# A change to a kernel

A Trainium2 kernel in raw Bass. Each change is traced through the code before it is run; then its result is given, and at the end why.

## The inputs

From the reference program:

~~~python
kernel_name = 'mk_conv_attn_hybrid_d2_conv_nchw1024_r4_29b6e8'
~~~

The reference program's inputs, by name, type and shape:

~~~text
x: float32 [16, 256, 14, 14]
L0_conv_w1: float32 [64, 256, 1, 1]
L0_conv_b1: float32 [64]
L0_conv_g1: float32 [64]
L0_conv_be1: float32 [64]
L0_conv_w2: float32 [64, 64, 3, 3]
L0_conv_b2: float32 [64]
L0_conv_g2: float32 [64]
L0_conv_be2: float32 [64]
L0_conv_w3: float32 [256, 64, 1, 1]
L0_conv_b3: float32 [256]
L0_conv_g3: float32 [256]
L0_conv_be3: float32 [256]
L0_conv_residual_scale: float32 [1]
L1_attn_w_qkv: float32 [256, 768]
L1_attn_w_out: float32 [256, 256]
L1_attn_b_out: float32 [256]
L1_ffn_gate_w: float32 [256, 8]
L1_ffn_gate_b: float32 [8]
L1_ffn_w1: float32 [8, 256, 1024]
L1_ffn_b1: float32 [8, 1024]
L1_ffn_w2: float32 [8, 1024, 256]
L1_ffn_b2: float32 [8, 256]
~~~

## The kernel

This version passes the check below. Parts that the changes do not touch are left out, as marked.

~~~python
from contextlib import ExitStack
import concourse.bass as bass
from concourse import mybir
F32 = mybir.dt.float32
I32 = mybir.dt.int32
FR = mybir.dt.float32r
U32 = mybir.dt.uint32
ALU = mybir.AluOpType
ACT = mybir.ActivationFunctionType
X = mybir.AxisListType.X
B, C, HW, SIDE = 16, 256, 196, 14
TOKENS = B * HW
MID = 64
HALF = HW // 2
TILES = B * 2
CHUNKS = 8
CW = 2 * HW
HEADS, DH = 16, 16
E, FF = 8, 1024
BN_EPS = LN_EPS = 1e-5
COLS = -(-TOKENS // 128)
NONE = E * COLS
ROW = C + E
SLOTS = (2 * TOKENS - E) // 128 + E
# ... lines 25 to 29 left out
EARLY = 4
LAG = {"in": 0, "norm": 1, "qkv": 2, "soft": 3, "ctx": 4, "out": 5, "norm2": 6}
STEPS = {
    "in": {"vec": ["mix0", "mix1"], "act": ["relu0", "relu1", "keep"], "pe": ["turn"]},
    "norm": {"vec": ["stat0", "stat1", "agg0", "agg1"], "act": ["norm0", "norm1", "xT"], "pe": ["xT"], "pool": ["bias"]},
# ... lines 35 to 41 left out
    "route": {"vec": ["bias", "max", "sub", "sum", "rec", "prob", "top0", "top1", "top2", "top3",
                      "at0", "at1", "at2", "at3", "den", "atf", "denr", "one1", "one2", "both", "run0", "comb",
                      "run1", "scale", "run2", "run3", "pos", "pos1", "pos2", "slot1", "slot2", "slots",
# ... lines 45 to 48 left out
SLOTS_A = B + 9
HOT_LAG = 11
POOL_HALVES = 14
RING = 6
# ... lines 53 to 55 left out
def moe_block(nc, x, w1t, w2t, w3t, norms, res_scale, wqkv, wout, bout, gate_w, gate_b, ew1, ew2, eb, out):
    split_w = nc.dram_tensor("split_weights", [E, 128, 2, 2 * UW], F32, kind="Internal").ap()
    norm_rows = nc.dram_tensor("normalised_rows", [TOKENS + 128, ROW], F32, kind="Internal").ap()
    ctx = ExitStack()
    with ctx:
        def sb(name, shape, dt=F32):
            return ctx.enter_context(nc.sbuf_tensor(name, shape, dt))
        def sem(name):
            return ctx.enter_context(nc.semaphore(name))
        img = sb("img", [128, B, 4 * HW])
        vecs = sb("vecs", [128, 3, 3, 2])
        bst = sb("bst", [128, 2, CHUNKS, 6])
# ... lines 68 to 70 left out
        coef = sb("coef", [128, 3, 2, 2])
        wq = sb("wq", [128, 2, 3 * C])
        wo = sb("wo", [128, 2, C])
        bo2 = sb("bo2", [HALF, 2, C])
        gw = sb("gw", [128, 2, E])
        gb = sb("gb", [HALF, 4, E])
        ident = sb("ident", [128, 128])
        ones = sb("ones", [HALF, 128])
        upper = sb("upper", [HALF, HALF])
        heads = sb("heads", [128, 128])
        iotf = sb("iotf", [128, NONE])
        expert_id = sb("expert_id", [HALF, 4, E])
# ... lines 83 to 96 stand in the diff
        top = sb("top", [HALF, 4, 8])
        topi = sb("topi", [HALF, 4, 8], U32)
        topf = sb("topf", [HALF, 4, 2])
        run = sb("run", [HALF, 2, 5, E])
        slot = sb("slot", [HALF, 3, 2, 4], I32)
        place = sb("place", [HALF, 2, 2, 2, 4])
        hot_row = sb("hot_row", [HALF, 4, 128], FR)
        hot_col = sb("hot_col", [HALF, 4, NONE], FR)
# ... lines 105 to 118 left out
        wset = sb("wset", [128, 2 * WSET], FR)
        bset = sb("bset", [128, 2 * BSET])
        xr = sb("xr", [128, 2, ROW])
        ids = sb("ids", [128, 4, 1], U32)
        ids_add = sb("ids_add", [128, 2, 1], U32)
        wsel = sb("wsel", [128, E])
        meta = sb("meta", [128, 2])
        raw = [wset[:, a * 3 * UW:a * 3 * UW + UW].bitcast(F32) for a in range(2)]
# ... lines 127 to 141 stand in the diff
            ek = mem("ek", [128, 2, 2, HW])
            vT = mem("vT", [128, 3, 2, HW])
            ekt = mem("ekt", [HALF, 2, 2, C])
            cT = mem("cT", [128, 2, 2, 128])
            pr = mem("pr", [128, 2, 2, C])
            xT2 = mem("xT2", [128, 2, 2, HW])
        xrTh = sb("xrTh", [128, 2, C], FR)
        xrTl = sb("xrTl", [128, 2, C], FR)
        hb = sb("hb", [128, 2, FF])
        hTh = sb("hTh", [128, 2, FF], FR)
        hTl = sb("hTl", [128, 2, FF], FR)
# ... lines 153 to 155 left out
        ps = ctx.enter_context(nc.psum_tensor("ps", [128, 8, 512], F32))
        psT, psX, psQ, psK, psV = (ps[:, n, :] for n in range(5))
        psE, psC, psL = ps[:, 5, :], ps[:, 6, :], ps[:, 7, :]
        s_x = [sem(f"x_loaded{q}") for q in range(4)]
        s_w1 = sem("conv1_weights_loaded")
        s_wc = sem("conv_weights_loaded")
        s_wa = sem("attention_weights_loaded")
        s_const = sem("constants_built")
        s_conv = sem("conv_products")
# ... lines 165 to 170 stand in the diff
        s_hrow = sem("one_hot_rows")
        s_hcol = sem("one_hot_columns")
        s_tmm = sem("table_products")
        s_tadd = sem("table_added")
        s_ids = sem("row_numbers_picked")
        s_kept = sem("row_numbers_kept")
        s_res = sem("residual_written")
        s_padw = sem("padding_written")
# ... lines 179 to 181 left out
        s_hi = sem("leading_part_made")
        s_lo = sem("rest_made")
# ... lines 184 to 202 left out
        ps_chunk = lambda c, n=128: ps[0:n, c, 0:CW]
        block = ctx.enter_context(nc.Block())
# ... lines 205 to 228 left out
        def _(sp):
            for q in range(4):
                for k in range(2):
                    sp.dma_start(img[:, 4 * q:4 * q + 4, k * HW:(k + 1) * HW],
                                 x[4 * q:4 * q + 4, k * 128:(k + 1) * 128, :].rearrange("b p n -> p b n")
                                 ).then_inc(s_x[q], 16)
                if q == 0:
                    for m in range(2):
# ... lines 237 to 246 stand in the diff
                    sp.wait_ge(s_lo, u - 1)
                src = ew1[u // 2] if u % 2 == 0 else ew2[u // 2]
                sp.dma_start(raw[u % 2].rearrange("p (k f) -> p k f", k=2 if u % 2 == 0 else 8),
                             src.rearrange("(k p) f -> p k f", p=128)).then_inc(s_raw[u % 2], 16)
            def store_parts(u):
                sp.wait_ge(s_hi, u + 1)
                sp.wait_ge(s_lo, u + 1)
                sp.dma_start(split_w[u // 2, :, u % 2, :],
# ... lines 255 to 257 left out
            sp.dma_start(wq[:, :, :], wqkv.rearrange("(k p) n -> p k n", p=128)).then_inc(s_wa, 16)
            sp.dma_start(wo[:, :, :], wout.rearrange("(k p) n -> p k n", p=128)).then_inc(s_wa, 16)
            sp.dma_start(gw[:, :, :], gate_w.rearrange("(k p) n -> p k n", p=128)).then_inc(s_wa, 16)
            for j in range(2):
                sp.dma_start(bo2[:, j, :], bout.rearrange("(a n) -> a n", a=1).to_broadcast([HALF, C])).then_inc(s_wa, 16)
            for j in range(4):
                sp.dma_start(gb[:, j, :], gate_b.rearrange("(a n) -> a n", a=1).to_broadcast([HALF, E])).then_inc(s_wa, 16)
            def load_part(e, n):
                p, w = e % 2, WSET // WPARTS
                if n or e:
                    sp.wait_ge(s_w, LOAD_E * e + 16 * n)
                if n < WPARTS:
                    sp.dma_start(wset[:, p * WSET + n * w:p * WSET + (n + 1) * w].bitcast(F32),
                                 split_w[e].rearrange("p m n -> p (m n)")[:, n * w:(n + 1) * w]).then_inc(s_w, 16)
                else:
                    sp.dma_start(bset[:, p * BSET:(p + 1) * BSET],
                                 eb[e:e + 1, :].to_broadcast([128, BSET])).then_inc(s_w, 16)
# ... lines 275 to 277 left out
            sp.wait_ge(s_const, NCONST)
            sp.dma_start(norm_rows[TOKENS:TOKENS + 128, :], padrow[:, :]).then_inc(s_padw, 16)
            sp.dma_start(out[TOKENS:TOKENS + 128, :], padrow[:, 0:C]).then_inc(s_padw, 16)
# ... lines 281 to 284 left out
            for u in range(EARLY):
                split_step(u)
            for n in range(SLOTS_A):
                if n + EARLY < UNITS:
                    split_step(n + EARLY)
                i = n - LAG["out"]
                if 0 <= i < B:
                    wait_for(sp, "out", "vec", "add", i)
                    sp.dma_start(out[i * HW:(i + 1) * HW, :].rearrange("(j p) d -> p j d", p=HALF),
                                 img[0:HALF, i, 0:2 * C].rearrange("p (j d) -> p j d", j=2)).then_inc(s_res, 16)
                if n > ROUTE_LAG and n % 2:
                    g = (n - ROUTE_LAG) // 2
                    wait_for(sp, "route", "vec", "scale", g)
                    wait_for(sp, "norm2", "act", "norm1", 2 * g + 1)
                    at = (2 * g) % RING
                    sp.dma_start(norm_rows[2 * g * HW:(2 * g + 2) * HW, :].rearrange("(j p) d -> p j d", p=HALF),
                                 rows[:, at:at + 2, :, :].rearrange("p i j d -> p (i j) d")
                                 ).then_inc(s_rows[g % (RING // 2)], 16)
                if n == UNITS - EARLY:
                    for a in range(2):
                        sp.wait_ge(s_split[a], 16 * UNITS // 2)
                if UNITS - EARLY <= n <= UNITS - EARLY + WPARTS:
                    load_part(0, n - UNITS + EARLY)
            load_expert(1)
            sp.wait_ge(s_tab, TAB_STEPS)
            ends = [sp.value_load(last_tile[0:1, e - 2:e - 1], min_val=1, max_val=SLOTS) for e in range(2, E)]
            for e in range(2, E):
                sp.wait_ge(s_y1, ends[e - 2])
                load_expert(e)
        @block.gpsimd
        def _(pool):
            count = [0]
            def built(ins):
# ... lines 318 to 325 stand in the diff
            built(pool.memset(lt[:, :, :], 1.0))
            built(pool.iota(tokid_i[:, :], pattern=[[HALF, TILES]], base=1, channel_multiplier=1))
            built(pool.iota(iot, pattern=[[1, NONE]], base=0, channel_multiplier=0))
            built(pool.affine_select(out=ident[:, :], in_=ident[:, :], compare_op=ALU.not_equal, fill=1.0,
                                     base=0, pattern=[[-1, 128]], channel_multiplier=1))
            built(pool.affine_select(out=upper[:, :], in_=upper[:, :], compare_op=ALU.is_gt, fill=0.0,
                                     base=0, pattern=[[1, HALF]], channel_multiplier=-1))
            hv = heads[:, :].rearrange("p (h d) -> p h d", d=DH)
            built(pool.affine_select(out=hv, in_=hv, compare_op=ALU.is_ge, fill=0.0,
                                     base=0, pattern=[[-DH, 8], [0, DH]], channel_multiplier=1))
            built(pool.affine_select(out=hv, in_=hv, compare_op=ALU.is_ge, fill=0.0,
                                     base=DH - 1, pattern=[[DH, 8], [0, DH]], channel_multiplier=-1))
            built(pool.affine_select(out=lt[:, :, :], in_=lt[:, :, :], compare_op=ALU.is_ge, fill=0.0,
                                     base=0, pattern=[[1, E], [-1, E]], channel_multiplier=0))
            built(pool.iota(cnti[:, :], pattern=[[0, E]], base=TOKENS + 1, channel_multiplier=1))
            built(pool.tensor_copy(spare[:, :], cnti[:, 0:1]))
            built(pool.tensor_copy(tokid[:, :], tokid_i[:, :]))
            built(pool.tensor_copy(iotf[:, :], iot))
            built(pool.memset(table[:, :], 0.0))
            for j in range(4):
                built(pool.tensor_copy(expert_id[:, j, :], iot[0:HALF, 0:E]))
            for j in range(4):
                built(pool.tensor_scalar(expert_row[:, j, :], expert_id[:, j, :], float(128 * COLS), None, ALU.mult))
            assert count[0] == NCONST
            def split_rest(u):
# ... lines 351 to 357 stand in the diff
                t = img[0:HALF, i, 0:2 * C]
                pool.tensor_tensor(t, t, bo2[:, :, :].rearrange("p j d -> p (j d)"), ALU.add).then_inc(S["norm"]["pool"], 1)
            def soft_q(i):
                p = i % 2
                wait_for(pool, "soft", "vec", "qrec", i)
                wait_for(pool, "ctx", "pe", "ctx", i - 2)
                pool.tensor_tensor(qn[:, p, :].rearrange("p (g d) -> p g d", d=DH),
                                   qe[:, p, :].rearrange("p (g d) -> p g d", d=DH),
                                   qr[:, p, 2, :].unsqueeze(2).to_broadcast([HALF, 2 * HEADS, DH]),
                                   ALU.mult).then_inc(S["soft"]["pool"], 1)
            pool.wait_ge(s_wa, 9 * 16)
            for n in range(SLOTS_A):
                if 0 <= n - HOT_LAG < POOL_HALVES:
                    hot_cols(pool, n - HOT_LAG)
                if 0 <= n - LAG["norm"] < B:
                    norm_bias(n - LAG["norm"])
                if 0 <= n - LAG["soft"] < B:
                    soft_q(n - LAG["soft"])
                if n + EARLY < UNITS:
                    split_rest(n + EARLY)
            pool.wait_ge(s_res, 16 * B)
            for a in range(RING // 2):
                pool.wait_ge(s_rows[a], 16 * len(range(a, B // 2, RING // 2)))
# ... lines 381 to 408 left out
            for m in range(SLOTS - 4, SLOTS + 2):
                pool_slot(m, m % 4)
            pool.wait_ge(s_add, 16 * SLOTS)
        @block.scalar
        def _(act):
            def split_leading(u):
                a = u % 2
                act.wait_ge(s_raw[a], 16 * (u // 2 + 1))
# ... lines 417 to 435 stand in the diff
            act.activation(rs[:, 4:5], rs[:, 3:4], ACT.Ln).then_inc(s_sp, 1)
            for u in range(2, 4):
# ... lines 438 to 445 stand in the diff
                    act.copy(img[:, 2 * c:2 * c + 2, (2 + h) * HW:(3 + h) * HW],
                             ps_chunk((2 * c + h) % 8).rearrange("p (b n) -> p b n", b=2)).then_inc(s_ca, 1)
            def in_relu(i):
                p = i % 2
                for k in range(2):
                    wait_for(act, "in", "vec", f"mix{k}", i)
                    act.activation(tc[:, p, k, :], tc[:, p, k, :], ACT.Relu,
                                   bias=coef[:, 2, 1, k:k + 1]).then_inc(S["in"]["act"], 1)
            def in_keep(i):
                wait_for(act, "in", "pe", "turn", i)
                act.copy(img[0:HALF, i, 0:2 * C], psT[0:HALF, :]).then_inc(S["in"]["act"], 1)
            def normalise(stage, which, i, n, out):
                act.wait_ge(S["root"]["vec"], n * len(STEPS["root"]["vec"]))
                for j in range(2):
                    act.activation(out[j], img[0:HALF, i, j * C:(j + 1) * C], ACT.Identity,
                                   scale=sm[:, n % 2, 1, which, j:j + 1],
                                   bias=sm[:, n % 2, 3, which, j:j + 1]).then_inc(S[stage]["act"], 1)
# ... lines 463 to 465 left out
            def norm2_norm(i, n):
                if i >= RING:
                    g = (i - RING) // 2
                    act.wait_ge(s_rows[g % (RING // 2)], 16 * (g // (RING // 2) + 1))
                normalise("norm2", 1, i, n, [rows[:, i % RING, j, 0:C] for j in range(2)])
            def norm_xT(i):
                wait_for(act, "norm", "pe", "xT", i)
                wait_for(act, "qkv", "pe", "k", i - 2)
                act.copy(xT[:, i % 2, :, :].rearrange("p k n -> p (k n)"), psX[:, 0:CW]).then_inc(S["norm"]["act"], 1)
            def soft_v(i):
                wait_for(act, "qkv", "pe", "v", i)
                wait_for(act, "out", "pe", "out", i - 3)
                act.copy(vT[:, i % 3, :, :].rearrange("p k n -> p (k n)"), psV[:, 0:CW]).then_inc(S["soft"]["act"], 1)
            def soft_exps(i):
# ... lines 480 to 482 left out
                for h in range(2):
                    act.activation(ek[:, p, h, :], psK[:, h * HW:(h + 1) * HW], ACT.Exp, bias=kx[:, p, 1, h:h + 1],
                                   accum_out=kx[:, p, 2, h:h + 1]).then_inc(S["soft"]["act"], 1)
                wait_for(act, "soft", "vec", "qsub", i)
                act.activation(qe[:, p, :], qe[:, p, :], ACT.Exp, scale=float(DH) ** -0.5).then_inc(S["soft"]["act"], 1)
            def soft_kT(i):
# ... lines 489 to 491 left out
                act.copy(ekt[:, p, :, :].rearrange("p j d -> p (j d)"), psE[0:HALF, :]).then_inc(S["soft"]["act"], 1)
            def ctx_proj(i):
                wait_for(act, "ctx", "pe", "proj", i)
                wait_for(act, "out", "pe", "out", i - 2)
                act.copy(pr[:, i % 2, :, :].rearrange("p k d -> p (k d)"), psE[:, :]).then_inc(S["ctx"]["act"], 1)
            def norm2_xT(i):
                wait_for(act, "norm2", "pe", "xT", i)
                wait_for(act, "norm2", "pe", "logits", i - 2)
                act.copy(xT2[:, i % 2, :, :].rearrange("p k n -> p (k n)"), psL[:, 0:CW]).then_inc(S["norm2"]["act"], 1)
# ... lines 501 to 503 left out
            for n in range(SLOTS_A):
                for stage, do in (("soft", soft_v), ("soft", soft_exps), ("in", in_relu),
                                  ("norm", lambda i: norm_norm(i, n)), ("norm2", lambda i: norm2_norm(i, n)),
                                  ("soft", soft_kT), ("in", in_keep), ("ctx", ctx_proj)):
                    if 0 <= n - LAG[stage] < B:
                        do(n - LAG[stage])
                if n >= ROUTE_LAG and n % 2 == 0 and (n - ROUTE_LAG) // 2 < B // 2:
                    route_exp((n - ROUTE_LAG) // 2)
                for stage, do in (("norm", norm_xT), ("norm2", norm2_xT)):
                    if 0 <= n - LAG[stage] < B:
                        do(n - LAG[stage])
                if n + EARLY < UNITS:
                    split_leading(n + EARLY)
            act.activation(rs[:, 2:3], rs[:, 1:2], ACT.Gelu)
            act.wait_ge(s_tab, TAB_STEPS)
            def pick_ids(i, r):
                column = act.value_load(tbi[0:1, 1, bass.ds(i, 1)], min_val=0, max_val=NONE)
                act.copy(ids[:, r % 4, :], table_ids[:, bass.ds(column, 1)]).then_inc(s_ids, 1)
            def keep_ids(i, r):
# ... lines 523 to 525 left out
                act.copy(ids_add[:, r % 2, :], ids[:, r % 4, :]).then_inc(s_kept, 1)
            def turned(i, p):
                act.wait_ge(s_eT, i + 1)
                act.copy(xrTh[:, p, :], ps[:, 0, 0:C]).then_inc(s_xhi, 1)
# ... lines 530 to 534 left out
            def turned_hidden(i, p):
                for h in range(2):
                    act.wait_ge(s_hT, 2 * i + h + 1)
                    act.copy(hTh[:, p, h * 512:(h + 1) * 512], ps[:, 3 + h, :]).then_inc(s_hhi, 1)
# ... lines 539 to 560 left out
                act_slot(m, m % 4)
        @block.tensor
        def _(pe):
            pe.wait_ge(s_w1, 32)
            for c in range(CHUNKS):
                if c % 2 == 0:
                    pe.wait_ge(s_x[c // 2], 32)
                for k in range(2):
                    last = pe.matmul(ps_chunk(c), w1s[:, k, :], img[:, 2 * c:2 * c + 2, k * HW:(k + 1) * HW],
# ... lines 570 to 592 stand in the diff
            def in_turn(i):
                p = i % 2
                wait_for(pe, "in", "act", "relu1", i)
                wait_for(pe, "in", "act", "keep", i - 1)
                if i > HOT_LAG:
                    pe.wait_ge(s_tadd, i - HOT_LAG)
                for j in range(2):
                    for k in range(2):
                        last = pe.transpose(psT[0:HALF, j * C + k * 128:j * C + (k + 1) * 128],
                                            tc[:, p, k, j * HALF:(j + 1) * HALF], ident[:, :])
                last.then_inc(S["in"]["pe"], 1)
            def norm_xT(i):
# ... lines 605 to 607 left out
                for k in range(2):
                    for j in range(2):
                        last = pe.transpose(psX[:, k * HW + j * HALF:k * HW + (j + 1) * HALF],
                                            xh[:, p, j, k * 128:(k + 1) * 128], ident[0:HALF, 0:HALF])
                last.then_inc(S["norm"]["pe"], 1)
            def qkv_q(i):
# ... lines 614 to 616 left out
                for j in range(2):
                    for k in range(2):
                        last = pe.matmul(psQ[0:HALF, j * C:(j + 1) * C], xT[:, p, k, j * HALF:(j + 1) * HALF],
                                         wq[:, k, 0:C], start=(k == 0), stop=(k == 1))
                last.then_inc(S["qkv"]["pe"], 1)
            def qkv_kv(i, dst, off, free):
# ... lines 623 to 625 left out
                for h in range(2):
                    for k in range(2):
                        last = pe.matmul(dst[:, h * HW:(h + 1) * HW], wq[:, k, off + h * 128:off + (h + 1) * 128],
                                         xT[:, p, k, :], start=(k == 0), stop=(k == 1))
                last.then_inc(S["qkv"]["pe"], 1)
            def soft_kT(i):
# ... lines 632 to 634 left out
                for j in range(2):
                    for h in range(2):
                        last = pe.transpose(psE[0:HALF, j * C + h * 128:j * C + (h + 1) * 128],
                                            ek[:, p, h, j * HALF:(j + 1) * HALF], ident[:, :])
                last.then_inc(S["soft"]["pe"], 1)
            def ctx_ctx(i):
# ... lines 641 to 644 left out
                for h in range(2):
                    for j in range(2):
                        last = pe.matmul(psC[:, h * 128:(h + 1) * 128], ekt[:, p, j, h * 128:(h + 1) * 128],
                                         qn[:, p, j * C + h * 128:j * C + (h + 1) * 128], start=(j == 0), stop=(j == 1))
                last.then_inc(S["ctx"]["pe"], 1)
            def ctx_proj(i):
                p = i % 2
                wait_for(pe, "ctx", "vec", "ctx1", i)
                wait_for(pe, "soft", "act", "kT", min(i + 1, B - 1))
                for h in range(2):
                    last = pe.matmul(psE[:, h * C:(h + 1) * C], cT[:, p, h, :], wo[:, h, :], start=True, stop=True)
                last.then_inc(S["ctx"]["pe"], 1)
            def out_out(i):
                wait_for(pe, "ctx", "act", "proj", i)
                for j in range(2):
                    for h in range(2):
                        last = pe.matmul(psC[0:HALF, j * C:(j + 1) * C], vT[:, i % 3, h, j * HALF:(j + 1) * HALF],
                                         pr[:, i % 2, h, :], start=(h == 0), stop=(h == 1))
                last.then_inc(S["out"]["pe"], 1)
            def norm2_xT(i):
                wait_for(pe, "norm2", "act", "norm1", i)
                wait_for(pe, "norm2", "act", "xT", i - 1)
                if i % 2 == 0:
                    wait_for(pe, "route", "vec", "bias", i // 2 - 1)
                for k in range(2):
                    for j in range(2):
                        last = pe.transpose(psL[:, k * HW + j * HALF:k * HW + (j + 1) * HALF],
                                            rows[:, i % RING, j, k * 128:(k + 1) * 128], ident[0:HALF, 0:HALF])
                last.then_inc(S["norm2"]["pe"], 1)
            def norm2_logits(i):
                wait_for(pe, "norm2", "act", "xT", i)
                wait_for(pe, "route", "vec", "bias", i // 2 - 1)
                for j in range(2):
                    at = CW + ((i % 2) * 2 + j) * E
                    for k in range(2):
                        last = pe.matmul(psL[0:HALF, at:at + E], xT2[:, i % 2, k, j * HALF:(j + 1) * HALF],
                                         gw[:, k, :], start=(k == 0), stop=(k == 1))
                last.then_inc(S["norm2"]["pe"], 1)
            def route_rank(g):
                wait_for(pe, "route", "vec", "run3", g)
                wait_for(pe, "norm2", "act", "xT", min(2 * g + 3, B - 1))
                pe.matmul(psL[0:HALF, CW + 32:CW + 64], upper[:, :], rt[:, 4].rearrange("p t e -> p (t e)"),
                          start=True, stop=False)
                pe.matmul(psL[0:HALF, CW + 32:CW + 64], ones[:, 0:HALF],
                          run[:, g % 2, 0:4, :].rearrange("p t e -> p (t e)"),
                          start=False, stop=True).then_inc(S["route"]["pe"], 1)
            def table_half(q):
                wait_for(pe, "in", "act", "keep", min(q + HOT_LAG, B - 1))
                if q:
                    pe.wait_ge(s_tadd, q)
                for t in range(4):
                    pe.wait_ge(s_hrow, 4 * q + t + 1)
                    pe.wait_ge(s_hcol, 4 * q + t + 1)
                    last = pe.matmul(psT[:, 0:NONE], hot_row[:, t, :], hot_col[:, t, :], start=(t == 0), stop=(t == 3))
                last.then_inc(s_tmm, 1)
            for n in range(SLOTS_A + 3):
                if n > HOT_LAG:
                    table_half(n - HOT_LAG - 1)
                if n == SLOTS_A - 1:
                    wait_for(pe, "route", "vec", "run3", B // 2 - 1)
                    pe.matmul(psX[:, 0:E], ones[:, :], run[:, (B // 2) % 2, 0, :], start=True, stop=True).then_inc(s_cntp, 1)
                for stage, do in (("out", out_out), ("qkv", lambda i: qkv_kv(i, psV, 2 * C, "v"))):
                    if 0 <= n - LAG[stage] < B:
# ... lines 708 to 710 left out
                for stage, lag, do in (("norm2", 1, norm2_logits), ("ctx", 0, ctx_ctx), ("soft", 0, soft_kT),
# ... lines 712 to 714 left out
                    if 0 <= n - LAG[stage] - lag < B:
                        do(n - LAG[stage] - lag)
            def x_turn(i, p, late):
# ... lines 718 to 720 left out
                for k in range(2):
                    last = pe.transpose(ps[:, 0, k * 128:(k + 1) * 128], xr[:, p, k * 128:(k + 1) * 128], ident[:, :])
                last.then_inc(s_eT, 1)
            def products(dst, hi, lo, parts, column, to_rest, width):
                for k in range(parts):
                    for n, (rows_k, rest) in enumerate(((hi, 0), (hi, to_rest), (lo, 0))):
                        last = pe.matmul(dst, rows_k[:, k * 128:(k + 1) * 128], wset[:, bass.ds(column(k) + rest, width)],
                                         start=(k == 0 and n == 0), stop=(k == parts - 1 and n == 2))
                return last
# ... lines 730 to 734 left out
            def hidden(i, p, e):
                off = (e & 1) * WSET
                pe.wait_ge(s_xlo, i + 1)
                for h in range(2):
                    if not isinstance(i, int) or i >= 1:
                        pe.wait_ge(s_hb, 2 * i - 1 + h)
                    products(ps[:, 1 + h, :], xrTh[:, p, :], xrTl[:, p, :], 2,
                             lambda k: off + W1HI + k * FF + h * 512, W1LO - W1HI, 512).then_inc(s_h, 1)
            def h_turn(i, p):
                for h in range(2):
# ... lines 745 to 747 left out
                    for k in range(4):
                        last = pe.transpose(ps[:, 3 + h, k * 128:(k + 1) * 128],
                                            hb[:, p, h * 512 + k * 128:h * 512 + (k + 1) * 128], ident[:, :])
                    last.then_inc(s_hT, 1)
            def expert_out(i, p, e):
# ... lines 753 to 756 left out
                products(ps[:, 5, 0:C], hTh[:, p, :], hTl[:, p, :], 8,
# ... lines 758 to 781 left out
        def _(dve):
            V, I = nc.vector, s_sp
            done = [0]
            def chain(ins):
                ins.then_inc(s_cst, 1)
                done[0] += 1
                dve.wait_ge(s_cst, done[0])
            def coefficients(m, parts, halves, mult=None):
                P, H = slice(0, parts), slice(0, halves)
                for h in range(halves):
                    chain(V.bn_aggr(bmv[P, h, :], bst[P, h, :, :].rearrange("p c s -> p (c s)")))
                mean, var = bmv[P, H, 0], bmv[P, H, 1]
                v, y, t, d = (bn[P, n, H] for n in range(4))
                chain(V.tensor_scalar(v, var, BN_EPS, None, ALU.add))
                chain(V.tensor_scalar(y.bitcast(I32), v.bitcast(I32), 1, -1, ALU.logical_shift_right, ALU.bitwise_xor))
                chain(V.tensor_tensor(d, mean, vecs[P, m, 0, H], ALU.add))
                chain(V.tensor_scalar(y.bitcast(I32), y.bitcast(I32), MAGIC, None, ALU.add))
                for n in range(3):
                    chain(V.tensor_tensor(t, y, y, ALU.mult))
                    chain(V.scalar_tensor_tensor(out=t, in0=t, scalar=-0.5, in1=v, op0=ALU.mult, op1=ALU.mult))
                    chain(V.scalar_tensor_tensor(out=y, in0=t, scalar=1.5, in1=y, op0=ALU.add, op1=ALU.mult))
                V.tensor_tensor(d, vecs[P, m, 0, H], d, ALU.subtract)
                chain(V.tensor_tensor(coef[P, m, 0, H], y, vecs[P, m, 1, H], ALU.mult))
                chain(V.tensor_tensor(d, d, coef[P, m, 0, H], ALU.mult))
                last = V.tensor_tensor(coef[P, m, 1, H], d, vecs[P, m, 2, H], ALU.add)
                if mult is not None:
                    chain(last)
                    last = V.tensor_scalar(coef[P, m, :, :], coef[P, m, :, :], mult, None, ALU.mult)
                last.then_inc(s_fin, 1)
            for c in range(CHUNKS):
                dve.wait_ge(s_conv, c + 1)
# ... lines 813 to 827 stand in the diff
                    chain(V.bn_stats(bst[:, h, c, :], img[:, 2 * c:2 * c + 2, (2 + h) * HW:(3 + h) * HW]))
            dve.wait_ge(s_sp, 4)
            V.scalar_tensor_tensor(out=rs[:, 5:6], in0=rs[:, 0:1], scalar=0.0, in1=rs[:, 4:5], op0=ALU.max,
                                   op1=ALU.add).then_inc(s_sp, 1)
            dve.wait_ge(s_sp, 5)
            coefficients(2, 128, 2, rs[:, 5:6])
            dve.wait_ge(s_fin, 3)
            dve.wait_ge(s_const, NCONST)
# ... lines 836 to 839 left out
            def in_mix(i):
                p = i % 2
                wait_for(dve, "in", "pe", "turn", i - 2)
                for k in range(2):
                    V.scalar_tensor_tensor(out=tc[:, p, k, :], in0=img[:, i, (2 + k) * HW:(3 + k) * HW],
                                           scalar=coef[:, 2, 0, k:k + 1], in1=img[:, i, k * HW:(k + 1) * HW],
                                           op0=ALU.mult, op1=ALU.add).then_inc(S["in"]["vec"], 1)
                    fill()
            def stats(stage, which, i, n):
                p = n % 2
                for j in range(2):
                    V.bn_stats(stt[:, which, p, j, :], img[0:HALF, i, j * C:(j + 1) * C]).then_inc(S[stage]["vec"], 1)
# ... lines 852 to 857 left out
            def inverse_roots(n, lo, hi):
# ... lines 859 to 861 left out
                W, q = slice(lo, hi), n % 2
                v, y, t, m = (sm[:, q, a, W, :] for a in range(4))
                if n >= 3:
                    wait_for(dve, "norm", "act", "norm1", min(n - 3, B - 1))
# ... lines 866 to 887 left out
            def soft_maxes(i):
                p = i % 2
                wait_for(dve, "qkv", "pe", "k", i)
                V.tensor_reduce(kx[:, p, 0, :], psK[:, 0:CW].rearrange("p (h n) -> p h n", h=2), X,
# ... lines 892 to 901 left out
                V.tensor_tensor(qe[:, p, :].rearrange("p (g d) -> p g d", d=DH), q,
                                qr[:, p, 0, :].unsqueeze(2).to_broadcast([HALF, 2 * HEADS, DH]),
                                ALU.subtract).then_inc(S["soft"]["vec"], 1)
# ... lines 905 to 923 left out
            def out_add(i):
                wait_for(dve, "out", "pe", "out", i)
                wait_for(dve, "norm", "pool", "bias", i)
# ... lines 927 to 929 left out
            def over(v, k=E):
                return v.unsqueeze(2).to_broadcast([HALF, 4, k])
# ... lines 932 to 939 left out
            def route_choose(g):
                v = rv[:, g % 2]
                wait_for(dve, "norm2", "pe", "logits", 2 * g + 1)
                sig = step("bias", g)
                V.tensor_tensor(L, psL[0:HALF, CW:CW + 32].rearrange("p (t e) -> p t e", e=E), gb[:, :, :],
                                ALU.add).then_inc(*sig)
                yield
                sig = step("max", g, "bias")
# ... lines 948 to 950 left out
                V.tensor_tensor(L, L, over(v[:, 0, :]), ALU.subtract).then_inc(*sig)
            def route_top(g):
# ... lines 953 to 967 left out
                for t in range(4):
                    sig = step(f"at{t}", g, "top3" if t == 0 else None)
# ... lines 970 to 988 left out
                def run_step(t, reads):
                    sig = step(f"run{t}", g, reads)
                    dst = run[:, g % 2, t + 1, :] if t < 3 else run[:, (g + 1) % 2, 0, :]
                    V.tensor_tensor(dst, run[:, g % 2, t, :], both[:, t, :], ALU.add).then_inc(*sig)
# ... lines 993 to 997 left out
                rw = rows[:, (2 * g) % RING:(2 * g) % RING + 2, :, :].rearrange("p i j r -> p (i j) r")
                sig = step("scale", g, "comb")
                V.tensor_tensor(rw[:, :, C:ROW], comb, over(v[:, 4, :]), ALU.mult).then_inc(*sig)
# ... lines 1001 to 1004 left out
            def route_slots(g):
                v = rv[:, g % 2]
                wait_for(dve, "route", "pe", "rank", g)
                wait_for(dve, "norm2", "pe", "logits", min(2 * g + 3, B - 1))
                sig = step("pos", g)
                V.tensor_tensor(pos, psL[0:HALF, CW + 32:CW + 64].rearrange("p (t e) -> p t e", e=E),
                                expert_row[:, :, :], ALU.add).then_inc(*sig)
                yield
                for k, one in enumerate((one1, one2)):
# ... lines 1014 to 1041 left out
            def tile_table():
# ... lines 1043 to 1052 left out
                link(V.tensor_tensor(big[:, 0, 0:E, :], lt[:, :, :], ntl[:, 0, :].unsqueeze(1).to_broadcast([128, E, E]), ALU.mult))
# ... lines 1054 to 1061 left out
                link(V.tensor_tensor(big[:, 0], iotf[:, 0:64].unsqueeze(2).to_broadcast([128, 64, E]),
                                     ntl[:, 1, :].unsqueeze(1).to_broadcast([128, 64, E]), ALU.is_ge))
# ... lines 1064 to 1068 left out
                link(V.tensor_tensor(big[:, 1], big[:, 0], ntl[:, 0, :].unsqueeze(1).to_broadcast([128, 64, E]), ALU.mult))
# ... lines 1070 to 1074 left out
                link(V.tensor_tensor(tb[:, 3, :], iotf[:, 0:64], tb[:, 2, :], ALU.subtract))
# ... lines 1076 to 1098 left out
                for n in range(1, 6):
                    src = t5[:, 1:N4, n] if n < 4 else t5[:, 2:N4 + 1, n - 4]
                    link(V.scalar_tensor_tensor(out=packed[:, n % 2, 1:N4], in0=src, scalar=float(8 ** n),
# ... lines 1102 to 1107 left out
                link(V.tensor_tensor(is_expert, tb[:, 4, :].unsqueeze(2).to_broadcast([128, 64, E]),
                                     iotf[:, 0:E].unsqueeze(1).to_broadcast([128, 64, E]), ALU.is_equal))
                yield
                dve.wait_ge(s_tab, tab[0])
            for n in range(SLOTS_A):
                i = {stage: n - LAG[stage] for stage in LAG}
                on = {stage: 0 <= i[stage] < B for stage in LAG}
                g = (n - ROUTE_LAG) // 2
                pair = 0 <= g < B // 2
# ... lines 1117 to 1155 left out
                if 0 <= n - HOT_LAG < B:
# ... lines 1157 to 1159 left out
            for q in range(SLOTS_A - HOT_LAG - 1, B):
# ... lines 1161 to 1166 left out
            dve.wait_ge(s_tadd, B)
# ... lines 1168 to 1172 left out
            def turned_hidden(i, p):
                for h in range(2):
                    dve.wait_ge(s_hhi, 2 * i + h + 1)
                    part = slice(h * 512, (h + 1) * 512)
                    V.tensor_tensor(hTl[:, p, part], ps[:, 3 + h, :], hTh[:, p, part].bitcast(F32),
                                    ALU.subtract).then_inc(s_hlo, 1)
            def turned(i, p, e):
                dve.wait_ge(s_w, e * LOAD_E + LOAD_E)
                dve.wait_ge(s_xhi, i + 1)
                V.tensor_tensor(xrTl[:, p, :], ps[:, 0, 0:C], xrTh[:, p, :].bitcast(F32), ALU.subtract).then_inc(s_xlo, 1)
# ... lines 1183 to 1187 left out
            def bias_hidden(i, p, e):
                off = (e & 1) * BSET
                for h in range(2):
                    dve.wait_ge(s_h, 2 * i + h + 1)
                    V.tensor_tensor(hb[:, p, h * 512:(h + 1) * 512], ps[:, 1 + h, :],
                                    bset[:, bass.ds(off + h * 512, 512)], ALU.add).then_inc(s_hb, 1)
            def finish(i, p, e):
                off = (e & 1) * BSET
                dve.wait_ge(s_yp, i + 1)
                V.tensor_tensor(yb[:, p, :], ps[:, 5, 0:C], bset[:, bass.ds(off + FF, C)], ALU.add).then_inc(s_y1, 1)
# ... lines 1198 to 1202 left out
            def keep_row_ends(i, p, late):
# ... lines 1204 to 1208 left out
                V.tensor_tensor(wsel[:, :], xr[:, p, C:ROW],
# ... lines 1210 to 1225 left out
                    finish(m - 2, p, before)
                if not st or m < SLOTS:
                    keep_row_ends(m, p, late)
            for m in range(4):
                vec_slot(m, m % 2)
            with dve.Fori(1, SLOTS // 4) as g:
                of = experts_of(g)
                for q in range(4):
# ... lines 1234 to 1240 stand in the diff
MAGIC = 0x5F3759DF + 1
TAB_STEPS = 26
_NAMES = ["x", "w1t", "w2t", "w3t", "norms", "res_scale", "wqkv", "wout", "bout", "gate_w", "gate_b", "ew1", "ew2", "eb"]
def kernel(x, L0_conv_w1, L0_conv_b1, L0_conv_g1, L0_conv_be1, L0_conv_w2, L0_conv_b2, L0_conv_g2, L0_conv_be2,
           L0_conv_w3, L0_conv_b3, L0_conv_g3, L0_conv_be3, L0_conv_residual_scale, L1_attn_w_qkv, L1_attn_w_out,
           L1_attn_b_out, L1_ffn_gate_w, L1_ffn_gate_b, L1_ffn_w1, L1_ffn_b1, L1_ffn_w2, L1_ffn_b2):
    import numpy as np
    import concourse.bacc as bacc
    from concourse.bass_utils import run_bass_kernel_spmd
    vectors = [[L0_conv_b1, L0_conv_g1, L0_conv_be1], [L0_conv_b2, L0_conv_g2, L0_conv_be2],
               [L0_conv_b3, L0_conv_g3, L0_conv_be3]]
# ... lines 1252 to 1259 stand in the diff
        np.asarray(x).reshape(B, C, HW),
        np.asarray(L0_conv_w1).reshape(MID, C).T,
        np.asarray(L0_conv_w2).transpose(2, 3, 1, 0),
        np.asarray(L0_conv_w3).reshape(C, MID).T, norms,
        L0_conv_residual_scale, L1_attn_w_qkv, L1_attn_w_out, L1_attn_b_out,
        L1_ffn_gate_w, L1_ffn_gate_b, L1_ffn_w1, L1_ffn_w2,
        np.concatenate([np.asarray(L1_ffn_b1), np.asarray(L1_ffn_b2)], axis=1),
    ]
    nc = bacc.Bacc("TRN2", target_bir_lowering=False, num_devices=1)
    arrays, args = {}, []
    for name, value in zip(_NAMES, values):
        a = np.ascontiguousarray(value)
        arrays[f"in_{name}"] = a
        args.append(nc.dram_tensor(f"in_{name}", a.shape, mybir.dt.from_np(a.dtype), kind="ExternalInput").ap())
    args.append(nc.dram_tensor("out_0", (TOKENS + 128, C), F32, kind="ExternalOutput").ap())
    moe_block(nc, *args)
    r = run_bass_kernel_spmd(nc, [arrays], core_ids=[0])
    tokens = np.asarray(r.results[0]["out_0"])[:TOKENS]
    return np.ascontiguousarray(tokens.reshape(B, HW, C).transpose(0, 2, 1)).reshape(B, C, SIDE, SIDE)
~~~

## The check

Each version is built for the chip and then run in the instruction-level simulator with its race detector on. The run must end, and the outputs must be finite and agree with the reference within bounds. A version can fail by a data race, a semaphore race, a deadlock, NaN or inf, wrong values, a read of memory that it has not written, or a refusal by the build. The simulator fills memory that was never written with NaN and refuses most reads of bytes that still belong to an earlier tile.

## Change 1, to the kernel above

~~~diff
--- before.py
+++ after.py
@@ -83,14 +83,12 @@
         expert_row = sb("expert_row", [HALF, 4, E])
         tokid_i = sb("tokid_i", [HALF, TILES], I32)
         tokid = sb("tokid", [HALF, TILES])
-        tc = sb("tc", [128, 2, 2, HW])
         xT = sb("xT", [128, 2, 2, HW])
         stt = sb("stt", [HALF, 2, 2, 2, 6])
         mv = sb("mv", [HALF, 2, 2, 2, 2])
         sm = sb("sm", [HALF, 2, 4, 2, 2])
         qr = sb("qr", [HALF, 2, 3, 2 * HEADS])
         kx = sb("kx", [128, 2, 4, 2])
-        rows = sb("rows", [HALF, RING, 2, ROW])
         lg = sb("lg", [HALF, 2, 4, E])
         rt = sb("rt", [HALF, 12, 4, E])
         rv = sb("rv", [HALF, 2, 8, 4])
@@ -127,15 +125,24 @@
         part_hi = [wset[:, a * 3 * UW + UW:a * 3 * UW + 2 * UW] for a in range(2)]
         part_lo = [wset[:, a * 3 * UW + 2 * UW:(a + 1) * 3 * UW] for a in range(2)]
         with ExitStack() as scope:
-            pad = scope.enter_context(nc.sbuf_tensor("pad", [128, B * 256], F32))
-            mid2 = scope.enter_context(nc.sbuf_tensor("mid2", [MID, TOKENS], F32))
-            w1s = scope.enter_context(nc.sbuf_tensor("w1s", [128, 2, 128], F32))
-            w2s = scope.enter_context(nc.sbuf_tensor("w2s", [128, 6, MID], F32))
-            w3s = scope.enter_context(nc.sbuf_tensor("w3s", [MID, C], F32))
+            def mem(name, shape, dt=F32):
+                return scope.enter_context(nc.sbuf_tensor(name, shape, dt))
+            pad = mem("pad", [128, B * 256], FR)
+            mid2 = mem("mid2", [128, TOKENS], FR)
+            relu = mem("relu", [128, 2, CW])
+            w1s = mem("w1s", [128, 2, 128])
+            w2s = mem("w2s", [128, 9, MID])
+            w2h = mem("w2h", [128, 9, 2, MID], FR)
+            w2l = mem("w2l", [128, 9, 2, MID], FR)
+            w3s = mem("w3s", [128, C])
+            w3h = mem("w3h", [128, C], FR)
+            w3l = mem("w3l", [128, C], FR)
             padrow = scope.enter_context(nc.sbuf_tensor("padrow", [128, ROW], F32))
         with ExitStack() as scope:
             def mem(name, shape):
                 return scope.enter_context(nc.sbuf_tensor(name, shape, F32))
+            rows = mem("rows", [HALF, RING, 2, ROW])
+            tc = mem("tc", [128, 2, 2, HW])
             xh = mem("xh", [HALF, 2, 2, C])
             qe = mem("qe", [HALF, 2, 2 * C])
             qn = mem("qn", [HALF, 2, 2 * C])
@@ -165,6 +172,10 @@
         s_cst = sem("conv_stats")
         s_fin = sem("conv_coefficients")
         s_ca = sem("conv_applied")
+        s_wh = sem("conv_weights_leading")
+        s_wl = sem("conv_weights_rest")
+        s_ph = sem("conv_input_leading")
+        s_pl = sem("conv_input_rest")
         s_sp = sem("softplus_steps")
         S = {st: {en: sem(f"{st}_steps_of_{en}") for en in STEPS[st]} for st in STEPS}
         s_rows = [sem(f"normalised_rows_written{a}") for a in range(RING // 2)]
@@ -237,10 +248,10 @@
                         sp.dma_start(w1s[:, :, m * MID:(m + 1) * MID],
                                      w1t.rearrange("(k p) m -> p k m", p=128)).then_inc(s_w1, 16)
             sp.dma_start(vecs[:, :, :, :], norms).then_inc(s_wc, 16)
-            sp.dma_start(w2s[0:64, 0:3, :], w2t[0].rearrange("d i o -> i d o")).then_inc(s_wc, 16)
-            sp.dma_start(w2s[64:128, 0:3, :], w2t[1].rearrange("d i o -> i d o")).then_inc(s_wc, 16)
-            sp.dma_start(w2s[0:64, 3:6, :], w2t[2].rearrange("d i o -> i d o")).then_inc(s_wc, 16)
-            sp.dma_start(w3s[:, :], w3t).then_inc(s_wc, 16)
+            for h in range(2):
+                part = slice(h * MID, (h + 1) * MID)
+                sp.dma_start(w2s[part, :, :], w2t.rearrange("y x i o -> i (y x) o")).then_inc(s_wc, 16)
+                sp.dma_start(w3s[part, :], w3t).then_inc(s_wc, 16)
             sp.dma_start(rs[:, 0:1], res_scale.rearrange("(a b) -> a b", a=1).to_broadcast([128, 1])).then_inc(s_wc, 16)
             def load_matrix(u):
                 if u >= 2:
@@ -318,8 +329,7 @@
                 ins.then_inc(s_const, 1)
                 count[0] += 1
                 pool.wait_ge(s_const, count[0])
-            built(pool.memset(pad[:, :], 0.0))
-            built(pool.memset(w2s[64:128, 3:6, :], 0.0))
+            built(pool.memset(pad[:, :].bitcast(F32), 0.0))
             for t, v in ((ident, 0.0), (ones, 1.0), (upper, 1.0), (heads, 1.0), (padrow, 0.0)):
                 built(pool.memset(t[:, :], v))
             built(pool.memset(run[:, :, :, :], 0.0))
@@ -351,7 +361,18 @@
                 a = u % 2
                 pool.wait_ge(s_hi, u + 1)
                 pool.tensor_tensor(part_lo[a], raw[a], part_hi[a].bitcast(F32), ALU.subtract).then_inc(s_lo, 1)
-            for u in range(EARLY):
+            pool.wait_ge(s_wh, 2)
+            pool.tensor_tensor(w2l[:, :, :, :], w2s[:, :, :].unsqueeze(2).to_broadcast([128, 9, 2, MID]),
+                               w2h[:, :, :, :].bitcast(F32), ALU.subtract).then_inc(s_wl, 1)
+            pool.tensor_tensor(w3l[:, :], w3s[:, :], w3h[:, :].bitcast(F32), ALU.subtract).then_inc(s_wl, 1)
+            for u in range(2):
+                split_rest(u)
+            for c in range(CHUNKS):
+                pool.wait_ge(s_ph, CHUNKS + c + 1)
+                pool.wait_ge(s_ca, CHUNKS + c + 1)
+                at = mid2[MID:128, c * CW:(c + 1) * CW]
+                pool.tensor_tensor(at, relu[MID:128, c % 2, :], at.bitcast(F32), ALU.subtract).then_inc(s_pl, 1)
+            for u in range(2, EARLY):
                 split_rest(u)
             def norm_bias(i):
                 wait_for(pool, "norm", "act", "norm1", i)
@@ -417,19 +438,20 @@
                 if u >= 2:
                     act.wait_ge(s_split[a], 16 * (u // 2))
                 act.copy(part_hi[a], raw[a]).then_inc(s_hi, 1)
-            pv = pad[:, :].rearrange("p (b r c) -> p b r c", b=B, c=16)
-            act.wait_ge(s_const, 1)
+            act.wait_ge(s_wc, 16 * NCW)
+            act.copy(w2h[:, :, :, :], w2s[:, :, :].unsqueeze(2).to_broadcast([128, 9, 2, MID])).then_inc(s_wh, 1)
+            act.copy(w3h[:, :], w3s[:, :]).then_inc(s_wh, 1)
             for u in range(2):
                 split_leading(u)
+            def apply(layer, c):
+                n = layer * CHUNKS + c
+                if n >= 2:
+                    act.wait_ge(s_pl, n - 1)
+                act.activation(relu[:, c % 2, :], ps_chunk(c), ACT.Relu, bias=coef[:, layer, 1, 0:1],
+                               scale=coef[:, layer, 0, 0:1]).then_inc(s_ca, 1)
             act.wait_ge(s_fin, 1)
             for c in range(CHUNKS):
-                src = ps_chunk(c).rearrange("p (b r c) -> p b r c", b=2, c=SIDE)
-                for h in range(2):
-                    q = slice(64 * h, 64 * h + 64)
-                    dst = pv[q, 2 * c:2 * c + 2, 1 - h:15 - h, 1:15]
-                    for b in range(2):
-                        last = act.activation(dst[:, b], src[q, b], ACT.Relu, bias=coef[q, 0, 1, 0:1], scale=coef[q, 0, 0, 0:1])
-                last.then_inc(s_ca, 1)
+                apply(0, c)
             act.wait_ge(s_sp, 1)
             act.activation(rs[:, 2:3], rs[:, 1:2], ACT.Exp, scale=-1.0).then_inc(s_sp, 1)
             act.wait_ge(s_sp, 3)
@@ -438,8 +460,7 @@
                 split_leading(u)
             act.wait_ge(s_fin, 2)
             for c in range(CHUNKS):
-                act.activation(mid2[0:MID, c * CW:(c + 1) * CW], ps_chunk(c, MID), ACT.Relu,
-                               bias=coef[0:MID, 1, 1, 0:1], scale=coef[0:MID, 1, 0, 0:1]).then_inc(s_ca, 1)
+                apply(1, c)
             for c in range(CHUNKS):
                 for h in range(2):
                     act.wait_ge(s_conv, 2 * CHUNKS + 2 * c + h + 1)
@@ -570,23 +591,25 @@
                                      start=(k == 0), stop=(k == 1))
                 last.then_inc(s_conv, 1)
             pv = pad[:, :].rearrange("p (b r c) -> p b r c", b=B, c=16)
-            pe.wait_ge(s_const, 2)
-            pe.wait_ge(s_wc, 16 * NCW)
+            pe.wait_ge(s_wl, 2)
             for c in range(CHUNKS):
-                pe.wait_ge(s_ca, c + 1)
-                for t in range(6):
-                    r, d = (0, t) if t < 3 else (2, t - 3)
-                    for b in range(2):
-                        last = pe.matmul(ps[0:MID, c, b * HW:(b + 1) * HW], w2s[:, t, :],
-                                         pv[:, 2 * c + b, r:r + SIDE, d:d + SIDE],
-                                         start=(t == 0 and b == 0), stop=(t == 5), skip_group_check=True)
+                pe.wait_ge(s_pl, c + 1)
+                for t in range(9):
+                    r, d = t // 3, t % 3
+                    for n, w in enumerate((w2h, w2l)):
+                        last = pe.matmul(ps_chunk(c), w[:, t, :, :].rearrange("p a o -> p (a o)"),
+                                         pv[:, 2 * c:2 * c + 2, r:r + SIDE, d:d + SIDE],
+                                         start=(t == 0 and n == 0), stop=(t == 8 and n == 1))
                 last.then_inc(s_conv, 1)
             for c in range(CHUNKS):
                 for h in range(2):
                     n = 2 * c + h
                     pe.wait_ge(s_ca, CHUNKS + n + 1 if n < 8 else 2 * CHUNKS + n - 7)
-                    pe.matmul(ps_chunk(n % 8), w3s[:, h * 128:(h + 1) * 128], mid2[0:MID, c * CW:(c + 1) * CW],
-                              start=True, stop=True).then_inc(s_conv, 1)
+                    pe.wait_ge(s_pl, CHUNKS + c + 1)
+                    for k, w in enumerate((w3h, w3l)):
+                        last = pe.matmul(ps_chunk(n % 8), w[:, h * 128:(h + 1) * 128], mid2[:, c * CW:(c + 1) * CW],
+                                         start=(k == 0), stop=(k == 1))
+                    last.then_inc(s_conv, 1)
             pe.wait_ge(s_wa, 9 * 16)
             pe.wait_ge(s_const, NCONST)
             pe.wait_ge(s_ca, 4 * CHUNKS)
@@ -813,15 +836,28 @@
                 chain(V.bn_stats(bst[:, 0, c, :], ps_chunk(c)))
             dve.wait_ge(s_wc, 16 * NCW)
             coefficients(0, 128, 1)
+            pv = pad[:, :].rearrange("p (b r c) -> p b r c", b=B, c=16)
+            dve.wait_ge(s_const, 1)
+            for c in range(CHUNKS):
+                dve.wait_ge(s_ca, c + 1)
+                inside = pv[:, 2 * c:2 * c + 2, 1:15, 1:15]
+                src = relu[:, c % 2, :].rearrange("p (b r c) -> p b r c", b=2, c=SIDE)
+                V.tensor_copy(inside, src).then_inc(s_ph, 1)
+                dve.wait_ge(s_ph, c + 1)
+                V.tensor_tensor(inside[MID:128], src[MID:128], inside[MID:128].bitcast(F32),
+                                ALU.subtract).then_inc(s_pl, 1)
             V.scalar_tensor_tensor(out=rs[:, 1:2], in0=rs[:, 0:1], scalar=-1.0, in1=rs[:, 0:1], op0=ALU.mult,
                                    op1=ALU.max).then_inc(s_sp, 1)
             for c in range(CHUNKS):
                 dve.wait_ge(s_conv, CHUNKS + c + 1)
-                chain(V.bn_stats(bst[0:MID, 0, c, :], ps_chunk(c, MID)))
+                chain(V.bn_stats(bst[:, 0, c, :], ps_chunk(c)))
                 if c == 0:
                     dve.wait_ge(s_sp, 2)
                     V.tensor_scalar(rs[:, 3:4], rs[:, 2:3], 1.0, None, ALU.add).then_inc(s_sp, 1)
-            coefficients(1, MID, 1)
+            coefficients(1, 128, 1)
+            for c in range(CHUNKS):
+                dve.wait_ge(s_ca, CHUNKS + c + 1)
+                V.tensor_copy(mid2[:, c * CW:(c + 1) * CW], relu[:, c % 2, :]).then_inc(s_ph, 1)
             for c in range(CHUNKS):
                 for h in range(2):
                     dve.wait_ge(s_ca, 2 * CHUNKS + 2 * c + h + 1)
@@ -1234,7 +1270,7 @@
                     vec_slot(4 * g + q, q % 2, of[q], of[q + 1], of[q + 2], g * 32 + (q // 2) * 16 + 16)
             vec_slot(SLOTS, 0)
             vec_slot(SLOTS + 1, 1)
-NCONST = 29
+NCONST = 28
 WPARTS = 8
 LOAD_E = 16 * (WPARTS + 1)
 NCW = 6
@@ -1252,8 +1288,7 @@
     norms = np.zeros((128, 3, 3, 2), np.float32)
     for n, v in enumerate(vectors[0]):
         norms[0:MID, 0, n, 0] = norms[MID:128, 0, n, 0] = np.asarray(v)
-    for n, v in enumerate(vectors[1]):
-        norms[0:MID, 1, n, 0] = np.asarray(v)
+        norms[0:MID, 1, n, 0] = norms[MID:128, 1, n, 0] = np.asarray(vectors[1][n])
     for n, v in enumerate(vectors[2]):
         norms[:, 2, n, :] = np.asarray(v).reshape(2, 128).T
     values = [
~~~

### Trace

1. Hunks in order.
- `tc` and `rows` leave the outer allocation.
- First scope: `pad` and `mid2` become FR, `mid2` has 128 partitions; new `relu`, `w2h`, `w2l`, `w3h`, `w3l`; `w2s` is [128,9,64], `w3s` is [128,256].
- Second scope: `rows` and `tc` come first and reuse the first scope's bytes.
- New semaphores `s_wh`, `s_wl`, `s_ph`, `s_pl`.
- SP: four weight DMAs on `s_wc`, both partition halves.
- Pool: `pad` memset through an F32 view; `w2s` memset removed; `w2l`, `w3l` and the rest part of `mid2[64:128]` computed.
- ACT: `w2h`, `w3h` copies; `apply` writes `relu[:, c%2]` for layers 0 and 1.
- PE: conv2 has 9 taps × 2 matmuls over 128 partitions; conv3 has two matmuls per bank.
- DVE: fills `pad` and `mid2`; layer 1 statistics on 128 partitions.
- `NCONST` 28; host duplicates the layer 1 vectors.

2. Counts. `s_wc`: `vecs`, 2×2 weights, `rs` make 6 DMAs, equal to `NCW = 6`. `built` loses one call, 29 to 28. The `pad` memset is still first, so `dve.wait_ge(s_const, 1)` covers it.

3. Space, bytes per partition. First scope before: 16384+12544+1024+1536+1024+1056 = 33568. After: pad 16384, mid2 12544, relu 3136, w1s 1024, w2s 2304, w2h 4608, w2l 4608, w3s/w3h/w3l 3072, padrow 1056 = 48736. Second scope gains rows 12672 and tc 3136, which the outer level loses. Its printed members: xh 4096, qe 4096, qn 4096, ek 3136, vT 4704, ekt 4096, cT 2048, pr 4096, xT2 3136 = 33504, plus 15808 = 49312. The larger scope is 49312, against 33568+15808 = 49376 before: no growth.

4. `relu` ring, layer 0. `apply(0,c)` waits `s_pl >= c-1` for c≥2. DVE's subtract of chunk c−2 brings `s_pl` to c−1, and it follows the copy through `wait_ge(s_ph, c+1)`. c=2 waits 1, c=7 waits 6. DVE reads after `s_ca >= c+1`. Closed.

5. Ring, layer 1. n=8 waits 7 (chunk 6 of layer 0, slot 0), n=9 waits 8, n=10 waits 9 (Pool chunk 0), n=15 waits 14 (Pool chunk 5). Pool waits `s_ph >= 9+c`, so DVE's copy out of the slot is done as well. Can two engines mix on `s_pl`? Pool's first increment needs `s_ph >= 9`, the DVE copy after `s_ca >= 9`, after `s_fin >= 2`, after `s_conv >= 16`, after PE's `s_pl >= 8`. All eight DVE increments precede Pool's. `s_ph`, `s_wh`, `s_wl` each have one producer.

6. Cycle? Pool: `s_wh >= 2` needs only ACT after the loads. `split_rest(0,1)` need `split_leading(0,1)`, ahead of `s_fin`. ACT then does `split_leading(2,3)` before `apply(1,·)`: they wait `s_raw >= 32` and `s_split[a] >= 16`. `load_matrix(2)` waits `s_lo >= 1`, `load_matrix(3)` `s_lo >= 2`, `store_parts(0,1)` `s_lo >= 1, 2`; Pool gives these before its `mid2` loop. The order inside `split_step` is left out. The printed waits form no cycle.

7. PSUM. Conv2 writes bank c after `s_pl >= c+1`, which follows ACT's read (`s_ca >= c+1`); the bn_stats read finished before `s_fin >= 1`. One group per bank, `start` on the first matmul only, 392 columns. Conv3 bank n<8 waits `s_ca >= 9+n`, the end of `apply(1,n)`, and `s_pl >= 9+c`. n=7 needs `apply(1,7)`, which needs `s_pl >= 14`, free of PE. No collision.

8. Arithmetic. Partitions 0–63 of `pad` hold the leading part, 64–127 the rest; the weights repeat on both halves, so the contraction adds (hi+lo)·w. Output columns `(a o)` duplicate the 64 channels, matching the duplicated norms. Interior 1:15 with taps r,d in 0..2 is the 3×3 window; `(y x)` gives t = 3y+x. Without rounding on write the rest is zero and hi+lo itself is unchanged.

9. Aliasing with the second scope. Offsets, taken in allocation order. First scope: pad 0–16384, mid2 –28928, relu –32064, w1s –33088, w2s –35392, w2h –40000, w2l –44608, w3s/h/l –47680, padrow 47680–48736. Second: rows 0–12672, tc –15808, xh –19904, qe –24000, qn –28096, ek –31232, vT –35936, ekt –40032, cT –42080, pr –46176, xT2 46176–49312.
`tc` lies on `pad`: DVE writes it after `s_fin >= 3`, which follows `s_ca >= 32` and all of conv2. `rows` is later still. `qe`, `cT` (DVE), ACT's buffers and `qn` (Pool, after `qrec`) all follow conv3's end through the same chain.

10. `padrow` under `xT2`: is the DMA read ordered against `act.copy(xT2...)`? SP reads `padrow` after `s_const`, incrementing `s_padw`. Before the change padrow lay at 32512–33568 and xT2 at 30368–33504, so the same pair overlapped. That alone closes nothing; the difference is the slot. Before, slot 0 was 30368–31936 and only slot 1 (i=1) touched padrow. Now slot 0 is 46176–47744 and overlaps padrow's first 64 bytes, so the write at i=0, trip n=6, must already be ordered. No `s_padw` wait is printed; lines 281–284, right after the two DMAs on SP, and 501–503, before ACT's loop, are left out. The printed lines neither order this write nor show it unordered.

11. Operands. DVE `inside` is a partition dim plus three free dims with last run 14; both SBUF inputs of the subtracts start at partition 64, the same quadrant, which is what the Trainium skill page "VectorE: DVE Perf Modes" requires. Pool's subtract touches SBUF only, each core on its own partitions; `w2l` and `w3l` are disjoint. Pool's `w2s` read follows `s_wh >= 2`, itself after `s_wc >= 96`. The FR matmuls mix no dtype: both operands are FR, output on 128 partitions, 392 columns. The moving operand is a three-free-dim pattern, starting at odd column d=1; the earlier version used two free dims in F32. The halo of `pad` is written as F32 zeros and read as FR, like `wset`, which is loaded through an F32 view by DMA rather than by an engine. On these float32r restrictions the Trainium skill does not say.

12. Removed waits. PE's `s_const >= 2` is replaced by `s_pl`, behind DVE's `s_const >= 1`; `s_wc` by `s_wl >= 2`. ACT no longer touches `pad`. `bst` is rewritten only after the chained `bn_aggr`.

13. Weighing. No printed line yields a certain fault. Open points: float32r operand legality at build (step 11), then the `padrow`/`xT2` overlap one slot earlier (step 10). The riskiest new access that can be traced is the `relu` slot reuse across DVE and Pool, closed by `act.wait_ge(s_pl, n - 1)`. The version is expected to pass.

Verdict before the run: it passes the check (chance of passing: 62 in 100).

### Result

The version failed with a data race.

~~~text
RaceCondition: Serialization hazard (Pool instruction with Q7 core 0 reading SBUF partitions 64-79 then Pool instruction with Q7 core 4 reading SBUF partitions 64-79): the earlier instruction is Pool instruction #45 and engine Pool is only synchronized with Pool instructions through #43 when the current instruction issues; two Q7 cores both reading, or both writing, the same 16 SBUF partitions at the same time can corrupt data and hang the Pool engine (seen on trn2 hardware). Make the Pool engine wait for the earlier instruction's completion before it issues the current one.
Earlier instruction:
I-510 :  PL TensorTensor wait:S[conv_applied]>=16 out=[dt.float32r@mid2_set+203448:[[3136, 64], [1, 392]]] in=[dt.float32@relu_set+50568:[[784, 64], [1, 392]], dt.float32@mid2_set+203448:[[3136, 64], [1, 392]]] op=AluOpType.subtract  update:S[conv_input_rest]++1
Current instruction:
I-512 :  PL TensorTensor wait:S[leading_part_made]>=3 out=[dt.float32r@wset_set+4096:[[16384, 128], [1, 2048]]] in=[dt.float32@wset_set:[[16384, 128], [1, 2048]], dt.float32@wset_set+2048:[[16384, 128], [1, 2048]]] op=AluOpType.subtract  update:S[rest_made]++1
~~~

## Trying a fix

The message names two Pool subtracts. The earlier, I-510 (#45), is the last pass of the new `mid2` loop: it reads `relu[MID:128]`, 64 partitions from 64, so Q7 core 0 serves 64-79. The current, I-512, is `split_rest(2)`: 128 partitions from 0, so core 4 serves 64-79. Its only wait, `s_hi >= 3`, is met by ACT's `split_leading(2)`, before `apply(1, 0)`. Pool is synchronized through #43, c = 5, because `apply(1, 7)` waits `s_pl >= 14`. The new loop set this off. A repair can hold Pool until #45 completes. `s_pl` reaches 8 from DVE plus 8 from Pool, so one wait after the loop suffices. Entry needs none: ACT's `split_leading(3)` precedes `apply(1, 0)` and needs `load_matrix(3)`, which waits `s_lo >= 2`. Loop passes share one core mapping.

~~~diff
--- before.py
+++ after.py
@@ -373,4 +373,5 @@
                 at = mid2[MID:128, c * CW:(c + 1) * CW]
                 pool.tensor_tensor(at, relu[MID:128, c % 2, :], at.bitcast(F32), ALU.subtract).then_inc(s_pl, 1)
+            pool.wait_ge(s_pl, 2 * CHUNKS)
             for u in range(2, EARLY):
                 split_rest(u)
~~~

The wait for `s_pl >= 16` can pass only when all eight Pool subtracts have completed, so `split_rest(2)` starts with no core still on partitions 64-79. All sixteen increments lie ahead of it and none comes later, so it adds no cycle and no semaphore race. The Pool work printed after it starts at partition 0. The remaining risk is a hidden fault: `padrow` under slot 0 of `xT2`, whose ordering rests on left-out lines. Passing is more likely than not. Chance of passing: 77 in 100.

The patched version passed the check.

The run confirms that the patched version passes the check; it was not run on a chip. The wait cures the fault: it holds Pool for the completion of the last `mid2` subtract, and no earlier count of `s_pl` would cover that. It gives up the overlap of that subtract with `split_rest(2)` and no part of the change. The run also bears out that the entry to the loop is ordered without a wait of its own.

## Why change 1 failed

The rule is the message's: two Q7 cores must not both read, or both write, the same 16 partitions at once, even where the instructions share no bytes. Where all operands of a Pool compute instruction start on one partition, as in both subtracts here, its cores are counted from that start partition.

Before the change, the `w2s[64:128, 3:6, :]` memset was protected by the wait in `built`, and the `split_rest` calls that followed all started at partition 0.

The message reports corruption and hangs on trn2.

The trace in hindsight. Step 11 closed the deciding place with "Pool's subtract touches SBUF only, each core on its own partitions". It assumed the fixed mapping of cores to partitions for an instruction that starts at partition 64, which the message contradicts. Step 6 visited `split_rest` only in search of a cycle, and no step paired trip c=7 with the following `split_rest(2)`.

The printed code showed the two with only `pool.wait_ge(s_hi, u + 1)` between them, a wait met long before. Step 13's "No printed line yields a certain fault" and its expected pass were therefore false. The Trainium skill page "GPSIMD Engine Reference" warns that a core starts the next Pool instruction while others still run the previous one.

The counts and byte sums of steps 2, 3, 5, 9 and 10 recount correctly. The open points, the `padrow`/`xT2` overlap and the float32r operands, stand unchanged in the patched version. It built and ran with no race report, so neither is a fault under this check.

To carry over. When a change adds or moves a Pool compute instruction, or changes its start partition, check the Pool instructions before and after it: where the start partitions differ and the partitions that both read, or that both write, overlap, look for a wait on the earlier one's completion, direct or transitive, or an explicit drain, even if no bytes are shared.
